# Graph aggregation, eight-head attention and two expert layers over 1354 tokens

A Trainium2 kernel in raw Bass, and a series of changes to it. Each change is traced through the code, then its result is given.

The kernel is written as one instruction block per engine, and explicit semaphores order the blocks. In the first phase the sync engine loads the eleven 128-row tiles of the adjacency matrix into three rotating `adj0` slots. The scalar engine copies each tile into `adj_hi`, the vector engine forms the remainder `adj_lo`, and the vector engine also splits the scaled rows of `nat` into `hid_hi` and `hid_lo`. The tensor engine accumulates three products per tile in six PSUM banks and raises `s_g0_row` once per row; the sums are then added to `x_res`. Attention, a first expert layer, a second graph product and a second expert layer follow, and they reuse the same SBUF arena for other buffers.

## The inputs

The reference program's inputs, by name, type and shape:

~~~text
x: float32 [1354, 256]
adj: float32 [1354, 1354]
L0_gnn_W: float32 [256]
L0_ffn_ln1_g: float32 [256]
L0_ffn_ln1_b: float32 [256]
L0_ffn_ln2_g: float32 [256]
L0_ffn_ln2_b: float32 [256]
L0_ffn_wq: float32 [256, 256]
L0_ffn_bq: float32 [256]
L0_ffn_wk: float32 [256, 256]
L0_ffn_bk: float32 [256]
L0_ffn_wv: float32 [256, 256]
L0_ffn_bv: float32 [256]
L0_ffn_wo: float32 [256, 256]
L0_ffn_bo: float32 [256]
L0_ffn_router_w: float32 [256, 8]
L0_ffn_router_b: float32 [8]
L0_ffn_w1: float32 [8, 256, 1024]
L0_ffn_b1: float32 [8, 1024]
L0_ffn_w2: float32 [8, 1024, 256]
L0_ffn_b2: float32 [8, 256]
L1_gnn_W: float32 [256, 256]
L1_gnn_attn_l: float32 [256, 1]
L1_gnn_attn_r: float32 [256, 1]
L1_ffn_Wg: float32 [256, 8]
L1_ffn_bg: float32 [8]
L1_ffn_W1: float32 [8, 256, 1024]
L1_ffn_b1: float32 [8, 1024]
L1_ffn_W2: float32 [8, 1024, 256]
L1_ffn_b2: float32 [8, 256]
~~~

## The kernel

This version passes the check below. Parts that the changes do not touch are left out, as marked.

~~~python
from contextlib import ExitStack
import numpy as np
import concourse.bass as bass
from concourse import mybir
F32 = mybir.dt.float32
F32R = mybir.dt.float32r
BF16 = mybir.dt.bfloat16
I32 = mybir.dt.int32
ALU = mybir.AluOpType
ACT = mybir.ActivationFunctionType
AX_X = mybir.AxisListType.X
P = 128
N = 1354
D = 256
DT = D // P
T = -(-N // P)
NP = T * P
LAST = N - (T - 1) * P
H = 8
DK = D // H
QC = 452
QB = 4
THIRDS = 3
COVER = THIRDS * QC
PARTS = (4, 4, 3)
NC4 = NP // QB
KB = 3
KC = 452
E = 8
F = 1024
FT = F // P
CAP = int(np.ceil(N * 1.6 / E))
CAPP = CAP + CAP % 2
CT = -(-CAPP // P)
CREM = CAPP - (CT - 1) * P
# ... lines 36 to 38 left out
ROW = D + 1 + E
AWAY = 4096.0
WCOLS = DT * F + FT * D + FT + DT
# ... lines 42 to 44 left out
FAR = 1.0e6
UNDER = -87.3365
EPS = 1e-5
SCALE = float(1.0 / np.sqrt(np.float32(DK)))
GA = 8
GB = T - GA
X_PARTS = ((0, 4), (4, 8), (8, T))
C_ID = 0
C_TRI = C_ID + P
C_VALID = C_TRI + P
C_LT = C_VALID + T
C_OFF = C_LT + E * E
C_LE = C_OFF + E
C_K = C_LE + E * E
C_TILE = C_K + T
C_TOK = C_TILE + TILES1 + 1
C_SPARE = C_TOK + T
C_END = C_SPARE + 1
V_G1, V_B1, V_G2, V_B2, V_BQ, V_BK = (2 * i for i in range(6))
V_RB, V_GB = 12, 13
V_END = 14
# ... lines 66 to 80 left out
def build_program(nc, a, out):
    with ExitStack() as ctx:
# ... lines 83 to 86 left out
        def place(name, shape, dtype=F32, parts=P):
            offsets[name] = cursor[0]
            size = int(np.prod(shape)) * (2 if dtype == BF16 else 4)
            t = nc.alloc_sbuf_tensor_at(name, [parts] + list(shape), dtype, offset=cursor[0])
            cursor[0] += -(-size // 32) * 32
            assert cursor[0] <= top, (name, cursor[0], top)
            return t
# ... lines 94 to 130 left out
        slot = place("slot", [T, E])
        sa = place("sa", [T])
        sb_ = place("sb_", [T])
        skip = place("skip", [T])
        idx = place("idx", [2, T], I32)
        cnt = place("cnt", [E])
        tiles_e = place("tiles_e", [E])
        ends = place("ends", [E])
        starts = place("starts", [E])
        texp = place("texp", [TILES1 + 1])
        tile_expert = place("tile_expert", [TILES1 + 1], I32)
        zeros = place("zeros", [ROW])
        arena = cursor[0]
        assert arena + E * W1COLS * 4 <= top, (arena, top)
        w_l1 = place("w_l1", [E, W1COLS])
        half_l1 = arena + 4 * W1COLS * 4
        cursor[0] = arena
        adj0 = [place(f"adj0_{i}", [NP]) for i in range(3)]
        adj_hi = [place(f"adj_hi{i}", [NP], F32R) for i in range(2)]
        adj_lo = [place(f"adj_lo{i}", [NP], F32R) for i in range(2)]
        adj_end = cursor[0]
        cursor[0] = arena
        w_l0 = [place(f"w_l0_{i}", [WCOLS]) for i in range(2)]
        attn_at = cursor[0]
        v_all = place("v_all", [T, D])
        v_st = [place(f"v_st{i}", [T, 2 * DK]) for i in range(2)]
        q_st = [place(f"q_st{i}", [NP], F32R) for i in range(3)]
        k_st = [place(f"k_st{i}", [NP], F32R) for i in range(3)]
        expo = [place(f"expo{i}", [QC]) for i in range(8)]
        after_expo = cursor[0]
        cursor[0] = offsets["expo0"]
        hid_hi = place("hid_hi", [T, D], F32R)
        hid_lo = place("hid_lo", [T, D], F32R)
        cursor[0] = after_expo
        assert adj_end <= offsets["v_all"] + (T - 1) * D * 4
        ctx_raw = [place(f"ctx_raw{i}", [QC]) for i in range(2)]
        den_even = place("den_even", [DT, COVER])
        den_odd = place("den_odd", [DT, COVER])
        mx4 = place("mx4", [T, KB])
        negm = place("negm", [T])
        m_hl = place("m_hl", [2 * T], F32R)
        m_rows = place("m_rows", [P], F32R, 2 * T)
        cursor[0] = offsets["expo0"]
        proj = [place(f"proj{i}", [NC4]) for i in range(2)]
        proj_hi = [place(f"proj_hi{i}", [NC4], F32R) for i in range(2)]
        proj_lo = [place(f"proj_lo{i}", [NC4], F32R) for i in range(2)]
        assert cursor[0] <= offsets["ctx_raw0"]
        cursor[0] = attn_at
        xs0 = [place(f"xs0_{i}", [CT, D]) for i in range(2)]
        w_hi = [place(f"w_hi{i}", [B1AT], F32R) for i in range(2)]
        w_lo = [place(f"w_lo{i}", [B1AT], F32R) for i in range(2)]
        b_l0 = [place(f"b_l0_{i}", [FT + DT]) for i in range(2)]
        xs_t_all = place("xs_t_all", [DT, CAPP])
# ... lines 184 to 230 left out
        ps = ctx.enter_context(nc.psum_tensor("ps", [P, 8, 512], F32))
        def normed_dve(k, t=T - 1):
            return (k - 1) * ((T + 1) // 2) + t // 2 + 1
        def normed_act(k, t=T - 1):
            return (k - 1) * (T // 2) + (t + 1) // 2
        def scratch(name, shape):
            return nc.dram_tensor(name, shape, F32, kind="Internal").ap()
        q_hi_d, q_lo_d, k_hi_d, k_lo_d = (scratch(n, [D, NP]) for n in ("q_hi_d", "q_lo_d", "k_hi_d", "k_lo_d"))
        xs0_d, ys0_d = scratch("xs0_d", [SLOTS0, D]), scratch("ys0_d", [SLOTS0, D])
        xs1_d, sum_d = scratch("xs1_d", [SLOTS1, ROW]), scratch("sum_d", [NP + P, D])
        def sem(name):
            return ctx.enter_context(nc.semaphore(name))
        s_x = [sem(f"x_loaded{n}") for n in range(len(X_PARTS))]
        s_x1 = sem("graph0_added")
        s_const = sem("const_loaded")
        s_wts = sem("small_weights_loaded")
        s_adj0 = [sem(f"adj0_loaded{i}") for i in range(3)]
        s_ones = sem("ones_ready")
        s_step = sem("dve_step")
        s_var = sem("variance_ready")
        s_std = sem("std_ready")
        s_norm_dve = sem("normed_by_dve")
        s_norm_act = sem("normed_by_act")
        s_rstd = sem("inverse_std_ready")
        s_u1 = sem("block_input_ready")
        s_x1u = sem("two_residuals_added")
        s_hid = sem("hidden_ready")
        s_ahi = sem("adj0_high_ready")
        s_alo = sem("adj0_low_ready")
        s_g0_row = sem("graph0_row_done")
        s_x1 = sem("x1_ready")
        s_tr = sem("transposes_done")
        s_tr_act = sem("transposed_by_act")
        s_tr_dve = sem("transposed_by_dve")
        s_qk_ps = sem("qk_product_done")
        s_qk_raw = sem("qk_biased")
        s_qk_hi = sem("qk_high_ready")
        s_qk_lo = sem("qk_low_ready")
        s_qk_out = [sem(f"qk_written{i}") for i in range(2)]
        s_v_ps = sem("v_product_done")
        s_vz = sem("v_pad_zeroed")
        s_v = sem("v_ready")
        s_v_st = [sem(f"v_stack_loaded{i}") for i in range(2)]
        s_stack = [sem(f"qk_stack_loaded{i}") for i in range(3)]
        s_kone = sem("k_ones_ready")
        s_s1 = sem("max_slot_filled")
        s_mx = sem("max_slot_emptied")
# ... lines 278 to 372 left out
        UNITS = THIRDS * T
        CHUNKS = T * KB
        WTS = 16 * 7
        PRIMED = 1
# ... lines 377 to 379 left out
        GROUPS = [range(third * T + sum(PARTS[:n]), third * T + sum(PARTS[:n + 1]))
                  for third in range(H * THIRDS) for n in range(len(PARTS))]
        TURN = [(h + 1) * CHUNKS + h + min(2, (H - 1 - h) * CHUNKS) for h in range(H)]
        SLOTS = H * CHUNKS + H
        def chunk_of(slot):
            return divmod(slot - sum(at < slot for at in TURN), CHUNKS)
        FILL = TURN[0] + 7
        AHEAD = 8
        def slots_by(phase):
            return min(SLOTS, FILL + -(-SLOTS * (phase + 1) // len(GROUPS)) + min(phase + 1, AHEAD))
        YT_AT = 3
        @block.sync
        def _(sp):
            for n, (lo, hi) in enumerate(X_PARTS):
                sp.dma_start(x_res[:, lo:hi, :], a["x"][lo * P:hi * P, :].rearrange("(t p) d -> p t d", p=P)).then_inc(s_x[n], 16)
            sp.dma_start(const[:, :], a["const"]).then_inc(s_const, 16)
            sp.dma_start(rows[:, :, :].rearrange("p a d -> p (a d)"),
                         a["rows"].partition_broadcast(P)).then_inc(s_const, 16)
            adj = a["adj_t"].rearrange("(t p) n -> t p n", p=P)
            for j in range(3):
                sp.dma_start(adj0[j][:, :], adj[j]).then_inc(s_adj0[j], 16)
            for name, dst in (("vecs", vecs[:, :]), ("w_attn", w_attn[:, :, :, :]), ("w_graph", w_graph[:, :, 0:D]),
                              ("w_graph_t", w_graph_t[:, :, :]), ("attn_lr", attn_lr[:, :, :]),
                              ("w_router", w_router[:, :, :, :]), ("b2_l1", b2_l1[:, :])):
                sp.dma_start(dst, a[name]).then_inc(s_wts, 16)
            def load_row(slots, loaded, readers, j, k):
                sp.wait_ge(readers, j - 2)
                sp.dma_start(slots[k][:, :], adj[j]).then_inc(loaded[k], 16)
            for j in range(3, T):
                load_row(adj0, s_adj0, s_alo, j, j % 3)
            sp.wait_ge(s_zero, 1)
            sp.dma_start(xs0_d.rearrange("(k p) d -> p k d", p=P),
                         zeros[:, None, 0:D].to_broadcast([P, SLOTS0 // P, D])).then_inc(s_zfill, 16)
            sp.dma_start(xs1_d.rearrange("(k p) d -> p k d", p=P),
                         zeros[:, None, :].to_broadcast([P, TILES1, ROW])).then_inc(s_zfill, 16)
            sp.dma_start(sum_d[NP:NP + P, :], zeros[:, 0:D]).then_inc(s_zfill, 16)
            sp.wait_ge(s_g0_row, T)
            for e in range(2):
                sp.dma_start(w_l0[e][:, :], a["w_l0"][e]).then_inc(s_w0[e], 16)
            for n, (hi_d, lo_d, mt, c) in enumerate(qk_chunks):
                there = (slice(mt * P, mt * P + P), slice(c * NC4, c * NC4 + NC4))
                sp.wait_ge(s_qk_hi, n + 1)
                sp.dma_start(hi_d[there], proj_hi[n % 2].bitcast(F32)[:, :]).then_inc(s_qk_out[n % 2], 16)
                sp.wait_ge(s_qk_lo, n + 1)
                sp.dma_start(lo_d[there], proj_lo[n % 2].bitcast(F32)[:, :]).then_inc(s_qk_out[n % 2], 16)
            for k in range(2):
                sp.wait_ge(s_qk_out[k], 16 * len(qk_chunks))
            def load_stack(h):
                k, rows_at = h % 3, slice(h * DK, (h + 1) * DK)
                for b, src in enumerate((q_hi_d, q_hi_d, q_lo_d)):
                    sp.dma_start(q_st[k].bitcast(F32)[b * DK:(b + 1) * DK, :], src[rows_at, :]).then_inc(s_stack[k], 16)
                for b, src in enumerate((k_hi_d, k_lo_d, k_hi_d)):
                    sp.dma_start(k_st[k].bitcast(F32)[b * DK:(b + 1) * DK, :], src[rows_at, :]).then_inc(s_stack[k], 16)
            def load_values(k, h):
                sp.dma_start(v_st[k][:, :, 0:DK], v_all[:, :, h * DK:(h + 1) * DK]).then_inc(s_v_st[k], 16)
            def load_max(h):
                sp.wait_ge(s_mx, TURN[h] + 1)
                sp.dma_start(q_st[h % 3].bitcast(F32)[3 * DK:3 * DK + 2, :].rearrange("c (t p) -> c t p", p=P),
                             m_rows.bitcast(F32)[:, :]).then_inc(s_mload[h % 3], 16)
# ... lines 439 to 445 left out
            def store_third(h, third):
                rows_at = slice((h % 4) * DK, (h % 4 + 1) * DK)
                cols = slice(third * QC, (third + 1) * QC)
                n = h * THIRDS + third
                if n == 0:
                    sp.wait_ge(s_pad, 1)
                sp.wait_ge(s_cr, PRIMED + n + 1)
                for b, dst in enumerate((ctx_even, den_even, ctx_odd, den_odd)):
                    sp.dma_start(dst[rows_at, h // 4, cols],
                                 ctx_raw[n % 2][b * DK:(b + 1) * DK, :]).then_inc(s_cout[n % 2], 16)
# ... lines 456 to 468 left out
            def load_xs0(k, e):
                sp.dma_start(xs0[k][:, 0:CT - 1, :], xs0_d[bass.ds(e * CAPP, (CT - 1) * P), :]
                             .rearrange("(c p) d -> p c d", p=P)).then_inc(s_xs0[k], 16)
                sp.dma_start(xs0[k][0:CREM, CT - 1, :],
                             xs0_d[bass.ds(e * CAPP + (CT - 1) * P, CREM), :]).then_inc(s_xs0[k], 16)
            sp.wait_ge(s_scat, 16 * T)
            load_xs0(0, 0)
            load_xs0(1, 1)
            def experts(i, last):
                for k in range(2):
                    e = i * 2 + k
# ... lines 480 to 509 left out
            sp.wait_ge(s_b2_add, T)
            sp.dma_start(sum_d[0:NP, :].rearrange("(t p) d -> p t d", p=P), x_res[:, :, :]).then_inc(s_sum0, 16)
            for t in (1, 2):
                sp.wait_ge(s_x1_ps, t)
                sp.wait_ge(s_share, t)
                sp.dma_start(x1t[:, :], xs1_d[t * P:(t + 1) * P, :]).then_inc(s_x1l, 16)
            with sp.Fori(0, TILES1 - 3) as t:
                sp.wait_ge(s_x1_ps, t + 3)
                sp.wait_ge(s_share, t + 3)
                sp.dma_start(x1t[:, :], xs1_d[bass.ds(t * P + 3 * P, P), :]).then_inc(s_x1l, 16)
            sp.wait_ge(s_sum, 16 * TILES1)
            even = N // 64 * 64
# ... lines 522 to 526 left out
        def _(pool):
# ... lines 528 to 530 left out
            pool.memset(ones[:, :], 1.0).then_inc(s_ones, 1)
            pool.memset(v_all[:, T - 1, :], 0.0).then_inc(s_vz, 1)
            for k in range(2):
                pool.memset(v_st[k][:, 0:T - 1, DK:2 * DK], 1.0).then_inc(s_vz, 1)
# ... lines 535 to 542 left out
            pool.wait_ge(s_v_ps, T)
            pool.memset(ctx_even[:, :, COVER:NP], 0.0).then_inc(s_pad, 1)
            pool.wait_ge(s_zfill, 48)
            pool.wait_ge(s_norm_dve, normed_dve(3))
            pool.wait_ge(s_norm_act, normed_act(3))
            pool.wait_ge(s_idx, 1)
            for t in range(T):
                pool.indirect_dma_start(
                    out=xs0_d[:, :], out_offset=bass.IndirectOffsetOnAxis(ap=idx[:, 0, t:t + 1], axis=0),
                    in_=nat[:, t, :], in_offset=None, bounds_check=SLOTS0 - 1, oob_is_err=False).then_inc(s_scat, 16)
            pool.wait_ge(s_u2, T)
            pool.tensor_tensor(x_res[:, :, :], x_res[:, :, :], u[:, :, :], ALU.add).then_inc(s_x1u, 1)
            pool.wait_ge(s_scat, 16 * T)
            pool.memset(nat[:, :, :], 0.0).then_inc(s_gz, 1)
            pool.wait_ge(s_gz, 1)
            for k in range(2):
                pool.wait_ge(s_ys[k], PRIMED + 32 * (E // 2))
            for t in range(T):
                pool.indirect_dma_start(
                    out=nat[:, t, :], out_offset=None, in_=ys0_d[:, :],
                    in_offset=bass.IndirectOffsetOnAxis(ap=idx[:, 0, t:t + 1], axis=0),
                    bounds_check=SLOTS0 - 1, oob_is_err=False).then_inc(s_gath[t], 16)
            pool.wait_ge(s_norm_dve, normed_dve(5))
            pool.wait_ge(s_norm_act, normed_act(5))
            for n in range(2):
                pool.wait_ge(s_idx, 2 + n)
                for t in range(T):
                    pool.indirect_dma_start(
                        out=xs1_d[:, :], out_offset=bass.IndirectOffsetOnAxis(ap=idx[:, n, t:t + 1], axis=0),
                        in_=sent[:, t, :], in_offset=None, bounds_check=SLOTS1 - 1,
                        oob_is_err=False).then_inc(s_scat1, 16)
            pool.wait_ge(s_sum0, 16)
            for t in range(TILES1):
# ... lines 576 to 583 left out
        def _(act):
            def root(k):
                act.wait_ge(s_var, k)
                act.activation(std[:, :], var[:, :], ACT.Sqrt).then_inc(s_std, 1)
            def turned(r, g, b):
                for n in range(3):
                    lo, hi = 4 * n * P, min(4 * n + 4, T) * P
                    act.wait_ge(s_tr, 6 * r + 2 * n + 1)
                    if g is None:
                        act.activation(nt[:, 0, lo:hi], ps[:, 2 * n, 0:hi - lo], ACT.Identity).then_inc(s_tr_act, 1)
                    else:
                        act.activation(nt[:, 0, lo:hi], ps[:, 2 * n, 0:hi - lo], ACT.Identity,
                                       bias=vecs[:, b:b + 1], scale=vecs[:, g:g + 1]).then_inc(s_tr_act, 1)
            def normed(k, src, dst):
                act.wait_ge(s_rstd, k)
                for t in range(1, T, 2):
                    act.activation(dst[:, t, :], src[:, t, :], ACT.Identity, bias=shift[:, t:t + 1],
                                   scale=rstd[:, t:t + 1]).then_inc(s_norm_act, 1)
            root(1)
            normed(1, x_res, nat)
            for j in range(T):
                act.wait_ge(s_adj0[j % 3], 16 * (j // 3 + 1))
                if j >= 2:
                    act.wait_ge(s_g0_row, j - 1)
                act.activation(adj_hi[j % 2][:, :], adj0[j % 3][:, :], ACT.Identity).then_inc(s_ahi, 1)
            root(2)
            root(3)
            normed(2, x_res, nat)
            act.wait_ge(s_wts, WTS)
            turned(0, V_G1, V_B1)
            for n, (hi_d, lo_d, mt, c) in enumerate(qk_chunks):
                v = V_BQ if hi_d is q_hi_d else V_BK
                act.wait_ge(s_qk_ps, n + 1)
                if n >= 2:
                    act.wait_ge(s_qk_lo, n - 1)
                pads = v == V_BK and c == QB - 1
                real = N - c * NC4 if pads else NC4
                last = act.activation(proj[n % 2][:, 0:real], ps[:, n % 8, 0:real], ACT.Identity,
                                      bias=vecs[:, v + mt:v + mt + 1])
                if pads:
                    last = act.activation(proj[n % 2][:, real:NC4], ps[:, (n - c) % 8, 0:NC4 - real], ACT.Identity,
                                          bias=vecs[:, v + mt:v + mt + 1])
                last.then_inc(s_qk_raw, 1)
            def exps(g):
                act.wait_ge(s_s2, g + 1)
                if g >= 8:
                    act.wait_ge(s_av, PRIMED + g - 7)
                act.activation(expo[g % 8][:, :], ps[:, 3 + g % 3, 0:QC], ACT.Exp, scale=SCALE).then_inc(s_exp, 1)
            def copy_third(n):
                act.wait_ge(s_av, PRIMED + (n + 1) * T)
                act.wait_ge(s_cout[n % 2], PRIMED + n // 2 * 64)
                act.activation(ctx_raw[n % 2][:, :], ps[:, 6 + n % 2, 0:QC], ACT.Identity).then_inc(s_cr, 1)
            for t in range(T):
                act.activation(u[:, t, :], x_res[:, t, :], ACT.Identity, bias=shift_u[:, t:t + 1],
# ... lines 638 to 644 left out
            def weights_high(k, loaded):
                act.wait_ge(s_w0[k], loaded)
                for w in (W1, W2):
                    act.activation(w_hi[k][:, w], w_l0[k][:, w], ACT.Identity).then_inc(s_whi, 1)
            act.wait_ge(s_ctx, 4)
            weights_high(0, 16)
# ... lines 651 to 655 left out
            def rows_out(e, k, written):
                act.wait_ge(s_yo_ps, PRIMED + e + 1)
                act.wait_ge(s_ys[k], PRIMED + written)
                act.activation(y0[k][:, 0:2, :], ps[:, 6, :].rearrange("p (s d) -> p s d", d=D), ACT.Identity)
                act.activation(y0[k][0:CREM, 2, :], ps[0:CREM, 7, 0:D], ACT.Identity).then_inc(s_yo, 1)
            def expert0(i, k, first=False, more=True):
                e = i * 2 + k
                act.wait_ge(s_w1lo, e + 1)
# ... lines 664 to 675 left out
                for c in range(DT):
                    last = act.activation(y0_t[:, c, :], ps[:, 4 + c, 0:CAPP], ACT.Identity, bias=w_l0_b2[k][:, c:c + 1])
                last.then_inc(s_yt, 1)
            expert0(0, 0, first=True)
            expert0(0, 1)
# ... lines 681 to 703 left out
            def positive(j, k):
                act.activation(wgt[k][:, :], pq_rows[:, 0, :], ACT.Identity,
                               scale=fg[:, 0, bass.ds(j, 1)]).then_inc(s_t1, 1)
            act.wait_ge(s_fg, 1)
            for j in range(2):
# ... lines 709 to 725 left out
            def gelu1(t):
                e = act.value_load(tile_expert[0:1, bass.ds(t, 1)], min_val=0, max_val=E - 1)
                act.wait_ge(s_h1t_ps, t + 1)
                act.wait_ge(s_y1_ps, PRIMED + t)
                for f in range(FT):
                    last = act.activation(h1[:, f, :], ps[:, 4 + f // 4, (f % 4) * P:(f % 4 + 1) * P],
                                          ACT.Gelu_apprx_tanh, bias=w_l1[:, bass.ds(e, 1), B1AT + f])
                last.then_inc(s_h1, 1)
            with act.Fori(0, TILES1) as t:
                gelu1(t)
        @block.tensor
        def _(pe):
            def turn(r, k, src=nat):
                for n in range(3):
                    pe.wait_ge(s_norm_dve, normed_dve(k, min(4 * n + 3, T - 1)))
                    pe.wait_ge(s_norm_act, normed_act(k, min(4 * n + 3, T - 1)))
                    for c in range(DT):
                        for t in range(4 * n, min(4 * n + 4, T)):
                            last = pe.transpose(ps[:, 2 * n + c, (t - 4 * n) * P:(t - 4 * n + 1) * P],
                                                src[:, t, c * P:(c + 1) * P], ident)
                        last.then_inc(s_tr, 1)
            def turned(r):
                pe.wait_ge(s_tr_act, 3 * r + 3)
                pe.wait_ge(s_tr_dve, 3 * r + 3)
            def sums0(t):
                return ps[:, t // 2, (t % 2) * D:(t % 2 + 1) * D]
            for j in range(T):
                pe.wait_ge(s_hid, j + 1)
                pe.wait_ge(s_ahi, j + 1)
                for t in range(T):
                    rows_at = adj_hi[j % 2][:, t * P:(t + 1) * P]
                    pe.matmul(sums0(t), rows_at, hid_hi[:, j, :], start=j == 0 and t % 2 == 0, stop=False,
                              skip_group_check=True)
                    pe.matmul(sums0(t), rows_at, hid_lo[:, j, :], start=False, stop=False, skip_group_check=True)
                pe.wait_ge(s_alo, j + 1)
                for t in range(T):
                    mm = pe.matmul(sums0(t), adj_lo[j % 2][:, t * P:(t + 1) * P], hid_hi[:, j, :], start=False,
                                   stop=j == T - 1, skip_group_check=True)
                mm.then_inc(s_g0_row, 1)
            pe.wait_ge(s_const, 32)
            turn(0, 2)
            turned(0)
            pe.wait_ge(s_wts, WTS)
            for n, (hi_d, lo_d, mt, c) in enumerate(qk_chunks):
                w = w_attn[:, 0 if hi_d is q_hi_d else 1, :, :]
                if n >= 8:
                    pe.wait_ge(s_qk_raw, 4 * ((n - 8) // 4) + 4)
                for kt in range(DT):
                    mm = pe.matmul(ps[:, n % 8, 0:NC4], w[:, kt, mt * P:(mt + 1) * P],
                                   nt[:, kt, c * NC4:(c + 1) * NC4], start=kt == 0, stop=kt == DT - 1)
                mm.then_inc(s_qk_ps, 1)
            for t in range(T):
                if t < 8:
                    pe.wait_ge(s_qk_raw, 8 + 4 * (t // 4) + 4)
                else:
                    pe.wait_ge(s_v, t - 7)
                for kt in range(DT):
                    mm = pe.matmul(ps[:, t % 8, 0:D], nt[:, kt, t * P:(t + 1) * P], w_attn[:, 2, kt, :],
                                   start=kt == 0, stop=kt == DT - 1)
                mm.then_inc(s_v_ps, 1)
            def fill_slot(i):
# ... lines 787 to 791 left out
                else:
# ... lines 793 to 795 left out
                    pe.matmul(ps[:, i % 3, 0:KC], q_st[h % 3][0:3 * DK, (n // KB) * P:(n // KB + 1) * P],
                              k_st[h % 3][0:3 * DK, (n % KB) * KC:(n % KB + 1) * KC],
                              start=True, stop=True).then_inc(s_s1, 1)
            def scores(g):
                h, m = divmod(g, UNITS)
                third, kt = divmod(m, T)
                if m == 0:
                    pe.wait_ge(s_mload[h % 3], h // 3 * 16 + 16)
                if g >= 3:
                    pe.wait_ge(s_exp, PRIMED + g - 2)
                pe.matmul(ps[:, 3 + g % 3, 0:QC], k_st[h % 3][0:3 * DK + 2, kt * P:(kt + 1) * P],
                          q_st[h % 3][0:3 * DK + 2, third * QC:(third + 1) * QC],
                          start=True, stop=True).then_inc(s_s2, 1)
            def values(g, side, lo, hi):
                h, kt = g // UNITS, g % T
                at = 2 * DK * side
                return pe.matmul(ps[at:at + 2 * DK, 6 + g // T % 2, lo:hi], v_st[h % 2][:, kt, :], expo[g % 8][:, lo:hi],
                                 start=kt < 2, stop=kt == T - 1, skip_group_check=True)
            def group_values(group):
                first = group[0]
                if first % UNITS == 0:
                    pe.wait_ge(s_v_st[first // UNITS % 2], first // UNITS // 2 * 16 + 16)
                if first % T == 0 and first >= 2 * T:
                    pe.wait_ge(s_cr, PRIMED + first // T - 1)
                pe.wait_ge(s_exp, PRIMED + group[-1] + 1)
                for g in group:
# ... lines 822 to 874 left out
            def xs_in(k, e, need):
                pe.wait_ge(s_xs0[k], need)
                pe.wait_ge(s_xt, e)
                for c in range(DT):
                    for s in range(CT):
                        w = P if s < CT - 1 else CREM
                        mm = pe.transpose(ps[:, c, s * P:s * P + w], xs0[k][0:w, s, c * P:(c + 1) * P],
                                          const[0:w, C_ID:C_ID + w])
                mm.then_inc(s_xt_ps, 1)
            def exact(out, k, at, hi, lo, first, last):
                w_cols = slice(at, at + P)
                pe.matmul(out, w_hi[k][:, w_cols], hi, start=first, stop=False)
                pe.matmul(out, w_hi[k][:, w_cols], lo, start=False, stop=False)
                return pe.matmul(out, w_lo[k][:, w_cols], hi, start=False, stop=last)
            def rows_out(e):
                pe.wait_ge(s_yt, PRIMED + e + 1)
                pe.wait_ge(s_yo, PRIMED + e)
                for s in range(CT):
                    w = P if s < CT - 1 else CREM
                    for c in range(DT):
                        mm = pe.transpose(ps[0:w, 6 + s // 2, (s % 2) * D + c * P:(s % 2) * D + (c + 1) * P],
                                          y0_t[:, c, s * P:s * P + w], ident)
                mm.then_inc(s_yo_ps, 1)
            def expert0(i, k, first=False, more=True):
                e = i * 2 + k
                pe.wait_ge(s_w1lo, e + 1)
# ... lines 901 to 943 left out
            def spread(n):
                lo, hi = 4 * n * P, min(4 * n + 4, T) * P
                for kt in range(DT):
                    mm = pe.matmul(ps[:, 3 + n, 0:hi - lo], left_wide[:, kt, :], nt[:, kt, lo:hi],
                                   start=kt == 0, stop=kt == DT - 1)
                mm.then_inc(s_a1, 1)
# ... lines 950 to 954 left out
            pe.wait_ge(s_am1, 1)
            pe.matmul(ps[:, 6, 0:1], ones[0:1, :], a_max1[:, :], start=True, stop=True).then_inc(s_am_bc, 1)
            spread(2)
            pe.wait_ge(s_hg, T)
            def graph1(j, k, first):
                for t in range(GA):
                    mm = pe.matmul(ps[:, t, 0:D + 2], wgt[k][:, t * P:(t + 1) * P],
                                   hg[:, j, :] if first else hg[:, bass.ds(j, 1), :].rearrange("p a d -> p (a d)"),
                                   start=first, stop=False, skip_group_check=True)
                mm.then_inc(s_g1, 1)
# ... lines 965 to 985 left out
            for t in range(T):
                if t >= 6:
                    pe.wait_ge(s_b2_add, t - 5)
                pe.matmul(ps[:, 2 + t % 6, 0:D], comb_t[:, t * P:(t + 1) * P], b2_l1[:, :],
                          start=True, stop=True).then_inc(s_b2, 1)
            pe.wait_ge(s_b2_add, T)
            pe.wait_ge(s_w1, 32)
            pe.wait_ge(s_te, 1)
            def xs1_in(t):
                pe.wait_ge(s_x1l, t * 16 + 16)
                pe.wait_ge(s_x1t, t)
                for c in range(DT):
                    mm = pe.transpose(ps[:, 0, c * P:(c + 1) * P], x1t[:, c * P:(c + 1) * P], ident)
                mm.then_inc(s_x1_ps, 1)
# ... lines 1000 to 1010 left out
            def h1_turn(t):
                pe.wait_ge(s_h1pre, t + 1)
                pe.wait_ge(s_h1, t)
                for f in range(FT):
                    mm = pe.transpose(ps[:, 4 + f // 4, (f % 4) * P:(f % 4 + 1) * P], h1pre[:, f * P:(f + 1) * P], ident)
                mm.then_inc(s_h1t_ps, 1)
# ... lines 1017 to 1040 left out
        def _(dve):
            steps = [0]
            def step(ins):
                steps[0] += 1
                ins.then_inc(s_step, 1)
                dve.wait_ge(s_step, steps[0])
            roots = [0]
            def inverse_root(v, out):
                roots[0] += 1
                dve.tensor_scalar(var[:, :], v, EPS, None, ALU.add).then_inc(s_var, 1)
                dve.wait_ge(s_std, roots[0])
                step(dve.reciprocal(out[:, :], std[:, :]))
            def minus_mean(factor, out):
                return dve.scalar_tensor_tensor(out=out[:, :], in0=mv[:, :, 0], scalar=-1.0, in1=factor[:, :],
                                                op0=ALU.mult, op1=ALU.mult)
            def moments():
                for t in range(T):
                    last = dve.bn_aggr(mv[:, t, :], stats[:, t, :])
                step(last)
            def apply(t, src, dst):
                return dve.tensor_scalar(dst[:, t, :], src[:, t, :], mv[:, t, 0:1], rstd[:, t:t + 1],
                                         ALU.subtract, ALU.mult)
            def normed(src, dst, masked=False):
                moments()
                inverse_root(mv[:, :, 1], rstd)
                minus_mean(rstd, shift).then_inc(s_rstd, 1)
                for t in range(0, T, 2):
                    last = apply(t, src, dst)
                    if masked and t == T - 1:
                        step(last)
                        last = dve.tensor_scalar(dst[:, t, :], dst[:, t, :], valid[:, t:t + 1], None, ALU.mult)
                    last.then_inc(s_norm_dve, 1)
            def turned(r, g, b):
                for n in range(3):
                    lo, hi = 4 * n * P, min(4 * n + 4, T) * P
                    dve.wait_ge(s_tr, 6 * r + 2 * n + 2)
                    src = ps[:, 2 * n + 1, 0:hi - lo]
                    if g is None:
                        dve.tensor_copy(nt[:, 1, lo:hi], src).then_inc(s_tr_dve, 1)
                    else:
                        dve.tensor_scalar(nt[:, 1, lo:hi], src, vecs[:, g + 1:g + 2], vecs[:, b + 1:b + 2],
                                          ALU.mult, ALU.add).then_inc(s_tr_dve, 1)
            for n, (lo, hi) in enumerate(X_PARTS):
                dve.wait_ge(s_x[n], 16)
                for t in range(lo, hi):
                    last = dve.bn_stats(stats[:, t, :], x_res[:, t, :])
            step(last)
            normed(x_res, nat)
            dve.wait_ge(s_const, 32)
            for t in range(T):
                dve.wait_ge(s_norm_dve, normed_dve(1, t))
                dve.wait_ge(s_norm_act, normed_act(1, t))
                step(dve.tensor_tensor(nat[:, t, :], nat[:, t, :], rows[:, 2, :], ALU.mult))
                step(dve.tensor_copy(hid_hi[:, t, :], nat[:, t, :]))
                dve.tensor_tensor(hid_lo[:, t, :], nat[:, t, :], hid_hi.bitcast(F32)[:, t, :], ALU.subtract).then_inc(s_hid, 1)
                dve.wait_ge(s_ahi, t + 1)
                dve.tensor_tensor(adj_lo[t % 2][:, :], adj0[t % 3][:, :], adj_hi[t % 2].bitcast(F32)[:, :],
                                  ALU.subtract).then_inc(s_alo, 1)
            dve.tensor_copy(tri_b[:, :], const[:, C_TRI:C_TRI + P])
            dve.wait_ge(s_ones, 1)
            dve.tensor_copy(ones_b[:, :], ones[:, :])
            dve.wait_ge(s_g0_row, T)
            for b in range(6):
                w = min(2, T - 2 * b)
                dve.tensor_tensor(x_res[:, 2 * b:2 * b + w, :], x_res[:, 2 * b:2 * b + w, :],
                                  ps[:, b, 0:w * D].rearrange("p (t d) -> p t d", d=D), ALU.add).then_inc(s_x1, 1)
            for t in range(T):
                dve.wait_ge(s_x1, t // 2 + 1)
                last = dve.bn_stats(stats[:, t, :], x_res[:, t, :])
            step(last)
            moments()
            inverse_root(mv[:, :, 1], rstd_u)
            step(dve.tensor_tensor(rstd[:, :], rstd_u[:, :], rstd_u[:, :], ALU.mult))
            step(dve.tensor_tensor(rstd[:, :], rstd[:, :], mv[:, :, 1], ALU.mult))
            inverse_root(rstd[:, :], shift)
            step(dve.tensor_tensor(rstd[:, :], shift[:, :], rstd_u[:, :], ALU.mult))
            minus_mean(rstd_u, shift_u)
            minus_mean(rstd, shift).then_inc(s_rstd, 1)
            for t in range(0, T, 2):
                apply(t, x_res, nat).then_inc(s_norm_dve, 1)
            dve.wait_ge(s_wts, WTS)
            turned(0, V_G1, V_B1)
            for n in range(len(qk_chunks)):
# ... lines 1124 to 1128 left out
                dve.tensor_tensor(proj_lo[n % 2][:, :], proj[n % 2][:, :], proj_hi[n % 2].bitcast(F32)[:, :],
                                  ALU.subtract).then_inc(s_qk_lo, 1)
            dve.wait_ge(s_vz, 1)
            for t in range(T):
                w = P if t < T - 1 else LAST
                dve.wait_ge(s_v_ps, t + 1)
                dve.tensor_tensor(v_all[0:w, t, :], ps[0:w, t % 8, 0:D], rows[0:w, 0, :], ALU.add).then_inc(s_v, 1)
            def empty_slot(i):
                dve.wait_ge(s_s1, i + 1)
# ... lines 1138 to 1147 left out
            def neg_max(h, i):
                dve.wait_ge(s_mx, i + 1)
                dve.tensor_reduce(negm[:, :], mx4[:, :, :], AX_X, ALU.max).then_inc(s_mq, 1)
                dve.wait_ge(s_mq, h * 2 + 1)
                dve.tensor_scalar(m_hl[:, 0:T], negm[:, :], -1.0, None, ALU.mult).then_inc(s_mq, 1)
                dve.wait_ge(s_mq, h * 2 + 2)
                dve.scalar_tensor_tensor(out=m_hl[:, T:2 * T], in0=negm[:, :], scalar=-1.0, in1=m_hl.bitcast(F32)[:, 0:T],
                                         op0=ALU.mult, op1=ALU.subtract).then_inc(s_hl, 1)
            norms = [0]
            def normalize(c, cols, placed):
                def then(ins):
                    norms[0] += 1
                    ins.then_inc(s_cn, 1)
                    dve.wait_ge(s_cn, norms[0])
# ... lines 1162 to 1166 left out
                dve.tensor_tensor(ctx_even[:, c, cols], ctx_even[:, c, cols], den_even[:, c, cols],
                                  ALU.mult).then_inc(s_ctx, 1)
            for i in range(SLOTS):
                empty_slot(i)
# ... lines 1171 to 1177 left out
            def add_out(t):
                dve.wait_ge(s_wo, t + 1)
                dve.tensor_tensor(u[:, t, :], u[:, t, :], ps[:, t % 8, 0:D], ALU.add).then_inc(s_u2, 1)
                if t >= 1:
                    dve.wait_ge(s_u2, t)
                    dve.bn_stats(stats[:, t - 1, :], u[:, t - 1, :])
# ... lines 1184 to 1192 left out
            def over_e(v):
                return v[:, :, None].to_broadcast([P, T, E])
# ... lines 1195 to 1217 left out
            def row_number(dst, n):
                step(dve.tensor_scalar(skip[:, :], dst[:, :], 0.0, FAR, ALU.is_equal, ALU.mult))
                step(dve.tensor_tensor(skip[:, :], skip[:, :], dst[:, :], ALU.add))
                dve.tensor_scalar(idx[:, n, :], skip[:, :], -1.0, None, ALU.add).then_inc(s_idx, 1)
# ... lines 1222 to 1231 left out
            def xs_t(e):
                dve.wait_ge(s_xt_ps, e + 1)
                for c in range(DT):
                    last = dve.tensor_scalar(xs_t_all[:, c, :], ps[:, c, 0:CAPP], vecs[:, V_G2 + c:V_G2 + c + 1],
                                             vecs[:, V_B2 + c:V_B2 + c + 1], ALU.mult, ALU.add)
                last.then_inc(s_xs_f, 1)
                dve.wait_ge(s_xs_f, e + 1)
                dve.tensor_copy(xs_hi[:, :, :], xs_t_all[:, :, :]).then_inc(s_xs_hi, 1)
                dve.wait_ge(s_xs_hi, e + 1)
                dve.tensor_tensor(xs_lo[:, :, :], xs_t_all[:, :, :], xs_hi.bitcast(F32)[:, :, :],
                                  ALU.subtract).then_inc(s_xt, 1)
            def first_low(e, k):
                dve.wait_ge(s_whi, e * 2 + 1)
                dve.tensor_copy(b_l0[k][:, :], w_l0[k][:, B1AT:WCOLS])
                dve.tensor_tensor(w_lo[k][:, W1], w_l0[k][:, W1], w_hi[k].bitcast(F32)[:, W1],
                                  ALU.subtract).then_inc(s_w1lo, 1)
            def second_low(e, k):
                dve.wait_ge(s_whi, e * 2 + 2)
                dve.tensor_tensor(w_lo[k][:, W2], w_l0[k][:, W2], w_hi[k].bitcast(F32)[:, W2],
                                  ALU.subtract).then_inc(s_w2lo, 1)
            def expert0(i, k, more=True):
                e = i * 2 + k
                for f in range(FT):
# ... lines 1255 to 1259 left out
                    dve.tensor_tensor(h_lo[:, f, :], h0[f % 2][:, :], h_hi.bitcast(F32)[:, f, :],
                                      ALU.subtract).then_inc(s_hlo, 1)
                if more:
                    xs_t(e + 1)
# ... lines 1264 to 1278 left out
            for t in range(T):
                dve.wait_ge(s_gath[t], 16)
                dve.tensor_tensor(x_res[:, t, :], x_res[:, t, :], nat[:, t, :], ALU.add).then_inc(s_x2, 1)
                if t >= 1:
                    dve.wait_ge(s_x2, t)
# ... lines 1284 to 1321 left out
            def settle(n, banks, tiles):
                (b0, b1), (lo, hi) = banks, tiles
                step(dve.tensor_scalar(den[:, lo:hi], ps[:, b0:b1, D], 1.0e-9, None, ALU.add))
                step(dve.reciprocal(den[:, lo:hi], den[:, lo:hi]))
                for t in range(lo, hi):
                    dve.tensor_scalar(z[:, t, :], ps[:, b0 + t - lo, 0:D], den[:, t:t + 1], None,
                                      ALU.mult).then_inc(s_z, 1)
# ... lines 1329 to 1405 left out
            def h1_copy(t):
                dve.wait_ge(s_h1_ps, t + 1)
                dve.wait_ge(s_h1t_ps, t)
                dve.tensor_copy(h1pre[:, :].rearrange("p (b n) -> p b n", b=2), ps[:, 2:4, :]).then_inc(s_h1pre, 1)
            def y1_copy(t, first=False):
                dve.wait_ge(s_y1_ps, PRIMED + t + 1)
                if not first:
                    dve.wait_ge(s_sum, t * 16)
                dve.wait_ge(s_goal, t + 1)
                dve.tensor_scalar(y1t[:, :], ps[:, 6, 0:D], share[:, bass.ds(t, 1)], None, ALU.mult).then_inc(s_y1, 1)
# ... lines 1416 to 1428 left out
def _tiles(w):
    return w.reshape(-1, P, w.shape[-1]).transpose(1, 0, 2)
def _columns(v):
    return v.reshape(-1, P).T
def _experts(w1, b1, w2, b2):
    one = [np.concatenate([_tiles(w1[e]).reshape(P, -1), _tiles(w2[e]).reshape(P, -1), _columns(b1[e])]
                          + ([_columns(b2[e])] if b2 is not None else []), axis=1) for e in range(E)]
    return np.stack(one)
def kernel(**inputs):
# ... lines 1438 to 1466 left out
    aps = {k: nc.dram_tensor(k, v.shape, mybir.dt.from_np(v.dtype), kind="ExternalInput").ap() for k, v in arrays.items()}
    out = nc.dram_tensor("out", (N, D), F32, kind="ExternalOutput").ap()
# ... lines 1469 to 1471 left out
~~~

## The check

Each version is built for the chip and then run in the instruction-level simulator with its race detector on. The run must end, and the outputs must be finite and agree with the reference within bounds. A version can fail by a data race (a PSUM bank conflict among them), a semaphore race, a deadlock, NaN or inf, wrong values, a read of memory that it has not written, or a refusal by the build. The simulator fills memory that was never written with NaN and refuses most reads of bytes that still belong to an earlier tile.

## Change 1, to the kernel above

~~~diff
--- before.py
+++ after.py
@@ -146,9 +146,6 @@
         half_l1 = arena + 4 * W1COLS * 4
         cursor[0] = arena
         adj0 = [place(f"adj0_{i}", [NP]) for i in range(3)]
-        adj_hi = [place(f"adj_hi{i}", [NP], F32R) for i in range(2)]
-        adj_lo = [place(f"adj_lo{i}", [NP], F32R) for i in range(2)]
-        adj_end = cursor[0]
         cursor[0] = arena
         w_l0 = [place(f"w_l0_{i}", [WCOLS]) for i in range(2)]
         attn_at = cursor[0]
@@ -157,12 +154,6 @@
         q_st = [place(f"q_st{i}", [NP], F32R) for i in range(3)]
         k_st = [place(f"k_st{i}", [NP], F32R) for i in range(3)]
         expo = [place(f"expo{i}", [QC]) for i in range(8)]
-        after_expo = cursor[0]
-        cursor[0] = offsets["expo0"]
-        hid_hi = place("hid_hi", [T, D], F32R)
-        hid_lo = place("hid_lo", [T, D], F32R)
-        cursor[0] = after_expo
-        assert adj_end <= offsets["v_all"] + (T - 1) * D * 4
         ctx_raw = [place(f"ctx_raw{i}", [QC]) for i in range(2)]
         den_even = place("den_even", [DT, COVER])
         den_odd = place("den_odd", [DT, COVER])
@@ -255,8 +246,6 @@
         s_u1 = sem("block_input_ready")
         s_x1u = sem("two_residuals_added")
         s_hid = sem("hidden_ready")
-        s_ahi = sem("adj0_high_ready")
-        s_alo = sem("adj0_low_ready")
         s_g0_row = sem("graph0_row_done")
         s_x1 = sem("x1_ready")
         s_tr = sem("transposes_done")
@@ -405,8 +394,11 @@
             def load_row(slots, loaded, readers, j, k):
                 sp.wait_ge(readers, j - 2)
                 sp.dma_start(slots[k][:, :], adj[j]).then_inc(loaded[k], 16)
-            for j in range(3, T):
-                load_row(adj0, s_adj0, s_alo, j, j % 3)
+            with sp.Fori(0, (T - 3) // 3) as i:
+                for k in range(3):
+                    load_row(adj0, s_adj0, s_g0_row, i * 3 + (3 + k), k)
+            for j in range(3 + (T - 3) // 3 * 3, T):
+                load_row(adj0, s_adj0, s_g0_row, j, j % 3)
             sp.wait_ge(s_zero, 1)
             sp.dma_start(xs0_d.rearrange("(k p) d -> p k d", p=P),
                          zeros[:, None, 0:D].to_broadcast([P, SLOTS0 // P, D])).then_inc(s_zfill, 16)
@@ -601,11 +593,6 @@
                                    scale=rstd[:, t:t + 1]).then_inc(s_norm_act, 1)
             root(1)
             normed(1, x_res, nat)
-            for j in range(T):
-                act.wait_ge(s_adj0[j % 3], 16 * (j // 3 + 1))
-                if j >= 2:
-                    act.wait_ge(s_g0_row, j - 1)
-                act.activation(adj_hi[j % 2][:, :], adj0[j % 3][:, :], ACT.Identity).then_inc(s_ahi, 1)
             root(2)
             root(3)
             normed(2, x_res, nat)
@@ -747,21 +734,20 @@
             def turned(r):
                 pe.wait_ge(s_tr_act, 3 * r + 3)
                 pe.wait_ge(s_tr_dve, 3 * r + 3)
-            def sums0(t):
-                return ps[:, t // 2, (t % 2) * D:(t % 2 + 1) * D]
-            for j in range(T):
+            def graph0(j, k, first, last):
                 pe.wait_ge(s_hid, j + 1)
-                pe.wait_ge(s_ahi, j + 1)
                 for t in range(T):
-                    rows_at = adj_hi[j % 2][:, t * P:(t + 1) * P]
-                    pe.matmul(sums0(t), rows_at, hid_hi[:, j, :], start=j == 0 and t % 2 == 0, stop=False,
-                              skip_group_check=True)
-                    pe.matmul(sums0(t), rows_at, hid_lo[:, j, :], start=False, stop=False, skip_group_check=True)
-                pe.wait_ge(s_alo, j + 1)
-                for t in range(T):
-                    mm = pe.matmul(sums0(t), adj_lo[j % 2][:, t * P:(t + 1) * P], hid_hi[:, j, :], start=False,
-                                   stop=j == T - 1, skip_group_check=True)
+                    mm = pe.matmul(ps[:, t // 2, (t % 2) * D:(t % 2 + 1) * D], adj0[k][:, t * P:(t + 1) * P],
+                                   nat[:, j, :] if first else nat[:, bass.ds(j, 1), :].rearrange("p a d -> p (a d)"),
+                                   start=first and t % 2 == 0, stop=last, skip_group_check=True)
                 mm.then_inc(s_g0_row, 1)
+            for j in range(2):
+                pe.wait_ge(s_adj0[j], 16)
+                graph0(j, j, j == 0, False)
+            with pe.Fori(0, 3) as i:
+                for k in range(3):
+                    pe.wait_ge(s_adj0[(2 + k) % 3], i * 16 + (16 if k == 0 else 32))
+                    graph0(i * 3 + (2 + k), (2 + k) % 3, False, False)
             pe.wait_ge(s_const, 32)
             turn(0, 2)
             turned(0)
@@ -1090,12 +1076,7 @@
             for t in range(T):
                 dve.wait_ge(s_norm_dve, normed_dve(1, t))
                 dve.wait_ge(s_norm_act, normed_act(1, t))
-                step(dve.tensor_tensor(nat[:, t, :], nat[:, t, :], rows[:, 2, :], ALU.mult))
-                step(dve.tensor_copy(hid_hi[:, t, :], nat[:, t, :]))
-                dve.tensor_tensor(hid_lo[:, t, :], nat[:, t, :], hid_hi.bitcast(F32)[:, t, :], ALU.subtract).then_inc(s_hid, 1)
-                dve.wait_ge(s_ahi, t + 1)
-                dve.tensor_tensor(adj_lo[t % 2][:, :], adj0[t % 3][:, :], adj_hi[t % 2].bitcast(F32)[:, :],
-                                  ALU.subtract).then_inc(s_alo, 1)
+                dve.tensor_tensor(nat[:, t, :], nat[:, t, :], rows[:, 2, :], ALU.mult).then_inc(s_hid, 1)
             dve.tensor_copy(tri_b[:, :], const[:, C_TRI:C_TRI + P])
             dve.wait_ge(s_ones, 1)
             dve.tensor_copy(ones_b[:, :], ones[:, :])
~~~

The change drops the high and low splitting of `adj0` and `nat`, so that `graph0` multiplies them directly, and moves the row loads and most of the products into `Fori` loops. Two things are to be checked: whether `load_row` refills an `adj0` slot only after `s_g0_row` covers its previous row, and whether each `s_adj0` wait on the tensor engine covers the row that `graph0` reads.

`T` is 11. `load_row` now gets `s_g0_row`, which `mm.then_inc(s_g0_row, 1)` raises once per `graph0` call. Row `j` refills the slot of row `j - 3`, whose product brings the count to `j - 2`, the awaited value. The increment sits on the call's last matmul, and the Trainium skill's page "TensorE: Matmul & The Clock Gate" states that matmuls complete in program order, so all eleven reads are done. The loop loads rows 3 to 8, the remainder 9 and 10.

On the tensor engine rows 0 and 1 wait for 16. In the loop slot 2 serves rows 2, 5 and 8, its loads one to three, with waits 16, 32 and 48. Slot 0 serves rows 3, 6 and 9 and slot 1 rows 4, 7 and 10, their loads two to four, with waits 32, 48 and 64. Each refill follows the previous product, so at most one load per semaphore is in flight.

`s_hid` at `j + 1` covers the scaling of `nat[:, j, :]`, and after the scaling the vector engine writes `nat` again only behind `dve.wait_ge(s_g0_row, T)`. The scalar engine next writes `nat` in `normed(2, x_res, nat)`, which waits for `s_rstd` at 2, and the vector engine raises that count behind the same wait.

Verdict: it passes the check.

Result: the version passed the check.

## Change 2, to the kernel above

~~~diff
--- before.py
+++ after.py
@@ -405,8 +405,11 @@
             def load_row(slots, loaded, readers, j, k):
                 sp.wait_ge(readers, j - 2)
                 sp.dma_start(slots[k][:, :], adj[j]).then_inc(loaded[k], 16)
-            for j in range(3, T):
-                load_row(adj0, s_adj0, s_alo, j, j % 3)
+            with sp.Fori(0, (T - 3) // 3) as i:
+                for k in range(3):
+                    load_row(adj0, s_adj0, s_g0_row, i * 3 + (3 + k), k)
+            for j in range(3 + (T - 3) // 3 * 3, T):
+                load_row(adj0, s_adj0, s_g0_row, j, j % 3)
             sp.wait_ge(s_zero, 1)
             sp.dma_start(xs0_d.rearrange("(k p) d -> p k d", p=P),
                          zeros[:, None, 0:D].to_broadcast([P, SLOTS0 // P, D])).then_inc(s_zfill, 16)
~~~

The change issues the `adj0` row loads from a `Fori` loop with a static remainder, and makes `load_row` wait on `s_g0_row` in place of `s_alo`. Two things are to be checked: whether `s_g0_row` at `j - 2` implies that the scalar and vector engines have finished reading the slot, and whether loop and remainder load each row from 3 to `T - 1` once into slot `j % 3`.

Row `j` refills the slot of row `j - 3`. The scalar engine reads that slot in the activation that raises `s_ahi`, and the vector engine reads it in the subtraction that raises `s_alo`. For row `j - 3` the tensor engine waits for both counts at `j - 2`, and only then issues the `adj_lo` matmuls, the last of which raises `s_g0_row` to `j - 2`. The Trainium skill's page "PSUM — Partial Sum Buffer" states that scalar and vector queues are strict FIFO and that an increment attached to an engine instruction fires on its completion. So `s_g0_row` at `j - 2` implies that both reads have ended.

`(T - 3) // 3` is 2 for `T` = 11. The loop gives `j` = `i * 3 + (3 + k)`, rows 3 to 8, and `j % 3` equals `k`. The remainder starts at 9 and loads rows 9 and 10 into slots 0 and 1. Each row is loaded once, so the slots' semaphores end at 64, 64 and 48, the highest values that the scalar engine awaits.

The product of row 0 needs no later load, so the first refill is released.

Verdict: it passes the check.

Result: the version passed the check.

## Change 3, to the kernel above

~~~diff
--- before.py
+++ after.py
@@ -1090,12 +1090,7 @@
             for t in range(T):
                 dve.wait_ge(s_norm_dve, normed_dve(1, t))
                 dve.wait_ge(s_norm_act, normed_act(1, t))
-                step(dve.tensor_tensor(nat[:, t, :], nat[:, t, :], rows[:, 2, :], ALU.mult))
-                step(dve.tensor_copy(hid_hi[:, t, :], nat[:, t, :]))
-                dve.tensor_tensor(hid_lo[:, t, :], nat[:, t, :], hid_hi.bitcast(F32)[:, t, :], ALU.subtract).then_inc(s_hid, 1)
-                dve.wait_ge(s_ahi, t + 1)
-                dve.tensor_tensor(adj_lo[t % 2][:, :], adj0[t % 3][:, :], adj_hi[t % 2].bitcast(F32)[:, :],
-                                  ALU.subtract).then_inc(s_alo, 1)
+                dve.tensor_tensor(nat[:, t, :], nat[:, t, :], rows[:, 2, :], ALU.mult).then_inc(s_hid, 1)
             dve.tensor_copy(tri_b[:, :], const[:, C_TRI:C_TRI + P])
             dve.wait_ge(s_ones, 1)
             dve.tensor_copy(ones_b[:, :], ones[:, :])
~~~

The change reduces the vector engine's per-row work to the scaling of `nat`, which now increments `s_hid`, and removes its writes to `hid_hi`, `hid_lo` and `adj_lo` and its increments of `s_alo`. Two things are to be checked: whether `hid_hi`, `hid_lo` and `adj_lo` are written before the matmuls read them, and whether the waits on `s_alo` in the sync and tensor blocks can be met.

The diff deletes `step(dve.tensor_copy(hid_hi[:, t, :], nat[:, t, :]))` and the subtraction into `hid_lo`, the lines that filled these buffers for the graph product. It also moves `.then_inc(s_hid, 1)` to the scaling of `nat`. The tensor engine's `pe.wait_ge(s_hid, j + 1)` for `j` = 0 therefore passes once `nat[:, 0, :]` is scaled. Its next wait, `s_ahi` at 1, also passes, because the scalar engine still copies row 0 into `adj_hi`. The first matmul then takes `hid_hi[:, 0, :]` as its moving operand. The buffers sharing these bytes, such as `expo` and `proj`, are filled in later phases, so the read meets memory never written.

The waits on `s_alo` are a second fault. Its increment is deleted, so sync stops at row 3, which needs 1, and the tensor engine would stop at `pe.wait_ge(s_alo, j + 1)`. In the tensor engine's program, however, that wait stands after the first loop of matmuls. The read of `hid_hi` is met first, while work can still proceed.

Verdict: it reads memory that it has not written, or goes out of bounds.

Result: the version read memory that it had not written, or went out of bounds.

~~~text
RuntimeError: Attempt to read data for sbuf tensor hid_hi_121 (id: 78) accessed memory that's uninitialized
~~~
